# A change to a kernel

A Trainium2 kernel in raw Bass. Each change is traced through the code before it is run; then its result is given, and at the end why.

## The inputs

From the reference program:

~~~python
kernel_name = 'mk_adaln_d2_jaxref_r8_059e0f'
~~~

The reference program's inputs, by name, type and shape:

~~~text
L0_attn_x: float32 [1, 2048, 128]
L0_attn_norm_g: float32 [128]
L0_attn_norm_b: float32 [128]
L0_attn_qw: float32 [128, 128]
L0_attn_kw: float32 [128, 128]
L0_attn_vw: float32 [128, 128]
L0_attn_ow: float32 [128, 128]
L0_attn_ob: float32 [128]
L0_attn_ffn_norm_g: float32 [128]
L0_attn_ffn_norm_b: float32 [128]
L0_attn_w1: float32 [256, 128]
L0_attn_b1: float32 [256]
L0_attn_w2: float32 [128, 256]
L0_attn_b2: float32 [128]
L0_ffn_w_router: float32 [128, 8]
L0_ffn_w1: float32 [8, 128, 512]
L0_ffn_b1: float32 [8, 512]
L0_ffn_w2: float32 [8, 512, 128]
L0_ffn_b2: float32 [8, 128]
L0_c: float32 [1, 128]
L0_wmod: float32 [128, 768]
L1_attn_W_in: float32 [512, 128]
L1_attn_conv_w: float32 [256, 1, 4]
L1_attn_conv_b: float32 [256]
L1_attn_A_log: float32 [256, 16]
L1_attn_W_dt: float32 [256, 64]
L1_attn_b_dt: float32 [256]
L1_attn_W_B: float32 [16, 128]
L1_attn_W_C: float32 [16, 128]
L1_attn_W_out: float32 [128, 256]
L1_ffn_w_freq_real: float32 [128, 128]
L1_ffn_w_freq_imag: float32 [128, 128]
L1_ffn_bias: float32 [128]
L1_c: float32 [1, 128]
L1_wmod: float32 [128, 768]
~~~

## The kernel

This version passes the check below. Parts that the changes do not touch are left out, as marked.

~~~python
from contextlib import ExitStack
import numpy as np
import concourse.bass as bass
from concourse import mybir
ALU = mybir.AluOpType
ACT = mybir.ActivationFunctionType
AX = mybir.AxisListType
F32 = mybir.dt.float32
F32R = mybir.dt.float32r
BF16 = mybir.dt.bfloat16
P = 128
T = 2048
D = 128
TC = 512
NC = T // TC
NJ = TC // P
HEADS = 16
DH = D // HEADS
E = 8
HID = 512
NK = HID // P
NG = 6
NS = 16
DI = 256
ND = DI // P
TAPS = 4
RANK = 64
EPS = 1e-5
NP = NS // 2
NR = DH // 2
NCB = 4
AHEAD = 13
HALO = TAPS - 1
WIDTHS = [512, 512, 512, 512]
NL = len(WIDTHS)
# ... lines 36 to 39 left out
def build(nc, a, out):
    ctx = ExitStack()
    with ctx:
# ... lines 43 to 49 left out
        ident = sb("ident", [P, P])
        later = sb("later", [P, E, E + 1])
        sel = sb("sel", [96, 2 * NS], BF16)
        w_router = sb("w_router", [P, E])
# ... lines 54 to 57 left out
        b_e2 = sb("b_e2", [P, NJ, P])
        w_in = sb("w_in", [P, 4, P])
        w_cx = sb("w_cx", [P, ND, TAPS, P])
        w_dt = sb("w_dt", [P, ND, P])
        w_bc = sb("w_bc", [P, 96])
        w_out = sb("w_out", [P, ND, P])
        a_neg = sb("a_neg", [P, ND, NS])
        w_fft = sb("w_fft", [P, P])
        bias_row = sb("bias_row", [P, P])
        mods = sb("mods", [P, 8])
        gates = sb("gates", [P, 4, P])
        mhalf = sb("mhalf", [P, NJ])
        X = sb("X", [P, NC * NJ, D])
# ... lines 71 to 76 left out
        ln_x = sb("ln_x", [P, NJ, D])
        wts = sb("wts", [P, NL, P])
        wT = sb("wT", [P, P])
# ... lines 80 to 117 left out
        S = sbe("S", [P, DH, TC])
# ... lines 119 to 128 left out
        h2T = sb("h2T", [P, TC])
        h2h = sb("h2h", [P, NL, TC], F32R)
        h2l = sb("h2l", [P, NL, TC], F32R)
        h3T = sb("h3T", [P, HALO + TC])
        h4T = h3T[:, HALO:HALO + TC]
# ... lines 134 to 145 left out
        BCf = sb("BCf", [96, 2, TC])
        y2 = sb("y2", [P, ND, TC])
        cmp_ = y2[:, 1, :].rearrange("p (k t i j) -> p k t i j", k=2, t=NJ, i=E)
        gz = sb("gz", [P, 2 * ND, TC])
        xc = sb("xc", [P, ND, TC])
# ... lines 151 to 156 left out
        pO, pY0, pY1, pB = (ps(n) for n in ("pO", "pY0", "pY1", "pB"))
        pH01 = ctx.enter_context(nc.psum_tensor("pH01", [P, 2, TC], F32))
        pH0, pH1 = pH = [pH01[:, 0, :], pH01[:, 1, :]]
        pCT = ctx.enter_context(nc.psum_tensor("pCT", [P, 2, TC], F32))
        pC, pQ = pCT[:, 0, :], pCT[:, 1, :]
        pY = [pY0, pY1]
        pT = pH1
        pU = pCT
        def j4(ap):
            return ap.rearrange("p (j d) -> p j d", j=NJ)
        def half_of(t, c):
            return t[:, ND * (c % 2):ND * (c % 2) + ND, 0:WIDTHS[c]]
        def blocks(c):
            return WIDTHS[c] // P
        def rows_of(t, c):
            first = sum(WIDTHS[:c]) // P
            return t[:, first:first + blocks(c), :]
        def tokens(bank, c):
            return bank[:, 0:WIDTHS[c]].rearrange("p (j d) -> p j d", d=P)
        def alone(p):
            return p >= ALONE
        def totals(p):
            return (p + 2) // 2 if not alone(p) else ALONE // 2 + p + 1 - ALONE
        def col(n):
            return cols[:, COL[n]:COL[n] + 1]
        names = """ld_small ld_attn ld_ffn ld_moe ld_mam
# ... lines 183 to 188 left out
            moe_rt moe_lg moe_ex moe_w moe_wt moe_wts moe_bias moe_xb moe_h moe_g moe_g2 moe_acc
            mam_hist mam_xp mam_zp mam_gz mam_dtp mam_bc mam_bcs mam_xc mam_dt mam_u
            mam_st0 mam_st mam_cd mam_bB mam_ub mam_dA mam_sc mam_z mam_zs mam_zq mam_y mam_y2 mam_o mam_x
            fft_o fft_b fft_x vec_chain act_chain pool_chain out_done""".split()
        s = {n: sem(n) for n in names}
        ld_x = [sem(f"ld_x{c}") for c in range(NC)]
        mam_c = [sem(f"mam_c{i}") for i in range(NCB)]
        NSM, NAT, NFF, NMO, NMA = 6, 2, 2, 5, 10
# ... lines 197 to 229 stand in the diff
            sp.dma_start(cols[:, :], a["cols"]).then_inc(s["ld_small"], 16)
            xv = a["x"].rearrange("(c j p) d -> c p j d", c=NC, j=NJ)
            for c in range(NC):
                sp.dma_start(X[:, c * NJ:(c + 1) * NJ, :], xv[c]).then_inc(ld_x[c], 16)
                if c == 0:
                    sp.dma_start(ident[:, :], a["ident"]).then_inc(s["ld_small"], 16)
# ... lines 236 to 239 left out
            sp.dma_start(w_router[:, :], a["w_router"]).then_inc(s["ld_moe"], 16)
# ... lines 241 to 243 left out
            sp.dma_start(b_e2[:, :, :], a["b_e2"]).then_inc(s["ld_moe"], 16)
# ... lines 245 to 249 left out
            def store(c):
                sp.wait_ge(s["fft_x"], c + 1)
                sp.dma_start(rows_of(ov, c), outb[:, 0:blocks(c), :]).then_inc(s["out_done"], 16)
            for c in range(NL):
                w = WIDTHS[c]
                sp.wait_ge(s["mam_bcs"], c + 1)
                sp.dma_start(c_rows[c][:, 0:w], BCf[NS:2 * NS, c % 2, 0:w]).then_inc(s["mam_cd"], 16)
                sp.wait_ge(s["mam_cd"], 16 * (c + 1))
                for k in range(NP):
# ... lines 259 to 261 left out
                    rows = c_rows[c:c + 1, 2 * k:2 * k + 2, 0:w].to_broadcast([P, 2, w])
                    q = p % NCB
                    sp.dma_start(Crow[:, 2 * q:2 * q + 2, 0:w], rows).then_inc(mam_c[q], 16)
# ... lines 265 to 267 left out
            sp.wait_ge(s["out_done"], 16 * NL)
        @block.gpsimd
        def _(pool):
# ... lines 271 to 275 left out
            L = [0]
            def ln(c):
                J = blocks(c)
                pool.wait_ge(s["ln_stats"], L[0] + 1)
                pool.wait_ge(s["ln_xn"], L[0])
                pool.tensor_scalar(ln_nm[:, 0:J], ln_mv[:, 0:J, 0], -1.0, None, ALU.mult)
                link(pool.tensor_scalar(ln_ve[:, 0:J], ln_mv[:, 0:J, 1], EPS, None, ALU.add))
                link(pool.tensor_tensor(ln_rs[:, 0:J], ln_ve[:, 0:J], mhalf[:, 0:J], ALU.pow))
                pool.tensor_tensor(ln_nb[:, 0:J], ln_nm[:, 0:J], ln_rs[:, 0:J], ALU.mult).then_inc(s["ln_rstd"], 1)
                L[0] += 1
# ... lines 286 to 289 left out
            def output(p, o):
                m, w = 2 * p + o, WIDTHS[p // NP]
                h = slice(2 * (p % 2), 2 * (p % 2) + 2)
                if o == 0:
                    Z = Zev[:, h, 0:w]
                    if p >= 2:
                        pool.wait_ge(s["mam_y" if alone(p - 2) else "mam_zs"], totals(p - 2) if alone(p - 2) else p - 1)
                elif alone(p):
                    Z = ZS[:, h, 0:w]
                    pool.wait_ge(s["mam_y"], totals(p - 2))
                else:
                    Z = Zod[:, :, 0:w]
                    if p:
                        pool.wait_ge(s["mam_zs"], p)
                if o == 0:
                    pool.wait_ge(mam_c[p % NCB], 16 * (p // NCB + 1))
                pool.wait_ge(s["mam_sc"], 2 * m + 2)
                pool.tensor_tensor(Z, Hs[:, 2 * o:2 * o + 2, 0:w],
                                   Crow[:, 2 * (p % NCB) + o:2 * (p % NCB) + o + 1, 0:w].to_broadcast([P, ND, w]),
                                   ALU.mult).then_inc(s["mam_z"], 1)
                done["mam_z"] = m + 1
            def pair(p):
                h, w = slice(2 * (p % 2), 2 * (p % 2) + 2), WIDTHS[p // NP]
                pool.wait_ge(s["mam_z"], 2 * p + 2)
                if p >= 2 and p % 2 == 0:
                    pool.wait_ge(s["mam_y"], p // 2)
                elif p >= 2:
                    pool.wait_ge(s["mam_zq"], p // 2)
                pool.tensor_tensor(ZS[:, h, 0:w], Zev[:, h, 0:w], Zod[:, :, 0:w], ALU.add).then_inc(s["mam_zs"], 1)
                done["mam_zs"] = p + 1
                if p % 2:
                    pool.wait_ge(s["mam_zs"], p + 1)
                    pool.tensor_tensor(ZS[:, 0:ND, 0:w], ZS[:, 0:ND, 0:w], ZS[:, ND:2 * ND, 0:w],
                                       ALU.add).then_inc(s["mam_zq"], 1)
                    done["mam_zq"] = p // 2 + 1
# ... lines 325 to 350 left out
            for d in range(ND):
                pool.tensor_tensor(w_cx[:, d, :, :], w_cx[:, d, :, :], w_in[:, d:d + 1, :].to_broadcast([P, TAPS, P]),
                                   ALU.mult).then_inc(s["conv_w"], 1)
            for c in range(NC):
                for r in range(NR):
# ... lines 356 to 360 left out
                    pool.tensor_tensor(ZA[:, :, :], Qsb[:, 2 * (R % 2):2 * (R % 2) + 2, :], S[:, 2 * r:2 * r + 2, :],
                                       ALU.mult).then_inc(s["att_zo"], 1)
# ... lines 363 to 365 left out
                    pool.tensor_tensor(ZAs[:, R % 2, :], ZA[:, 0, :], ZA[:, 1, :], ALU.add).then_inc(s["att_zs"], 1)
# ... lines 367 to 372 left out
            pool.tensor_tensor(w_out[:, :, :], w_out[:, :, :], gates[:, 2:3, :].to_broadcast([P, ND, P]),
                               ALU.mult).then_inc(s["set_pool"], 1)
            def bias(c):
                if c:
                    pool.wait_ge(s["out_done"], 16 * c)
                pool.wait_ge(s["mam_x"], c + 1)
                J = blocks(c)
                pool.tensor_tensor(outb[:, 0:J, :], rows_of(X, c), bias_row[:, None, :].to_broadcast([P, J, D]),
                                   ALU.add).then_inc(s["fft_b"], 1)
            def route(c):
                w = WIDTHS[c]
                pool.wait_ge(s["h2_hi"], c + 1)
                pool.wait_ge(s["ln_evac"], E0[c])
                pool.tensor_tensor(h2l[:, c, 0:w], h2T[:, 0:w], h2h[:, c, 0:w].bitcast(F32),
                                   ALU.subtract).then_inc(s["h2_lo"], 1)
                done["h2_lo"] = c + 1
            def rows(c):
                w = WIDTHS[c]
                st, bc = ST[:, c % 2, 0:w], BCf[:, c % 2, 0:w]
                pool.wait_ge(s["mam_st0"], c + 1)
                pool.wait_ge(s["ln_rstd"], L[0])
                for name, count in done.items():
                    if count:
                        pool.wait_ge(s[name], count)
                link(pool.tensor_tensor(st[32:64, :], bc[32:64, :], st[32:64, :], ALU.subtract))
                link(pool.tensor_tensor(P1[64:96, 0:w], bc[64:96, :], st[64:96, :], ALU.subtract))
# ... lines 399 to 418 stand in the diff
            L = [0]
            def link(ins):
# ... lines 421 to 423 left out
            def sig(ins, name, count):
                ins.then_inc(s[name], 1)
                vec.wait_ge(s[name], count)
            def ln_stats(c):
                Xc = rows_of(X, c)
                vec.wait_ge(s["ln_rstd"], L[0])
# ... lines 430 to 435 left out
                ins.then_inc(s["ln_stats"], 1)
            def gn(g, gamma, beta):
                link(vec.bn_aggr(gn_mv[:, :], gn_st[:, :, :].rearrange("p c k -> p (c k)")))
                vec.tensor_copy(gn_me[:, 0:1], gn_mv[:, 0:1])
                vec.scalar_tensor_tensor(gn_me[:, 1:2], gn_mv[:, 0:1], gn_mv[:, 0:1], gn_mv[:, 1:2],
                                         ALU.mult, ALU.add).then_inc(s["gn_m"], 1)
# ... lines 442 to 445 left out
                vec.tensor_scalar(gn_ve[:, :], gn_ve[:, :], -1.0, EPS, ALU.mult, ALU.add).then_inc(s["gn_v"], 1)
# ... lines 447 to 450 left out
                vec.tensor_scalar(gn_sb[:, 1:2], gn_sb[:, 1:2], -1.0, None, ALU.mult).then_inc(s["gn_ready"], 1)
            def ln0_stats(c):
# ... lines 453 to 458 left out
                ins.then_inc(s["ln_stats"], 1)
# ... lines 460 to 511 left out
                sig(vec.scalar_tensor_tensor(hT[:, c, :], att_t[:, :], col("ob"), hT[:, c, :], ALU.add, ALU.add),
                    "att_x2", c + 1)
# ... lines 514 to 542 left out
            vec.tensor_copy(g_freq[:, 1, :], pH1[:, 0:P]).then_inc(s["fr_sb"], 1)
# ... lines 544 to 546 left out
            vec.scalar_tensor_tensor(w_fft[:, :], pH0[:, 0:P], 1.0 / D, gates[:, 3, :], ALU.mult, ALU.mult).then_inc(s["fft_w"], 1)
            vec.wait_ge(s["exp_A"], 1)
            vec.tensor_scalar(a_neg[:, :, :], a_neg[:, :, :], -1.0, None, ALU.mult).then_inc(s["neg_A"], 1)
            def ffn_x1(c):
                vec.wait_ge(s["ffn_tok"], c + 1)
                Xc = X[:, c * NJ:(c + 1) * NJ, :]
                sig(vec.tensor_tensor(Xc, Xc, j4([pB, pC][c % 2][:, :]), ALU.add), "ffn_x1", c + 1)
            for c in range(NC):
# ... lines 555 to 557 left out
                vec.scalar_tensor_tensor(x3T[:, c % 2, :], pY[c % 2][:, :], col("b2"), hT[:, c, :], ALU.add,
                                         ALU.add).then_inc(s["ffn_x3"], 1)
                if c:
                    ffn_x1(c - 1)
# ... lines 562 to 571 stand in the diff
                link(vec.tensor_reduce(mx, logits, AX.X, ALU.max))
                vec.tensor_tensor(lg[:, 0:J, :], logits, over(mx), ALU.subtract).then_inc(s["moe_lg"], 1)
                vec.wait_ge(s["moe_ex"], c + 1)
                link(vec.tensor_reduce(sm, ex[:, 0:J, :], AX.X, ALU.add))
                link(vec.reciprocal(rs, sm))
                link(vec.tensor_tensor(pr[:, 0:J, :], ex[:, 0:J, :], over(rs), ALU.mult))
                full = [P, J, E, E]
                G, M = cmp_[:, 0, 0:J, :, :], cmp_[:, 1, 0:J, :, :]
                link(vec.tensor_tensor(G, pr[:, 0:J, None, :].to_broadcast(full), pr[:, 0:J, :, None].to_broadcast(full), ALU.is_gt))
                link(vec.tensor_tensor(M, G, later[:, None, :, 0:E].to_broadcast(full), ALU.mult))
                link(vec.tensor_tensor(G, M, M.rearrange("p t i j -> p t j i"), ALU.subtract))
                link(vec.tensor_reduce(rank[:, 0:J, :], G, AX.X, ALU.add))
# ... lines 584 to 593 stand in the diff
                for j in range(blocks(c)):
                    Xj = rows_of(X, c)[:, j, :]
                    ins = vec.scalar_tensor_tensor(Xj, pO[:, j * P:(j + 1) * P], wts[:, c, j * E + e:j * E + e + 1], Xj,
                                                   ALU.mult, ALU.add)
                sig(ins, "moe_acc", g + 1)
            def step(c):
                d_ = half_of(dt, c)
# ... lines 601 to 618 stand in the diff
                    vec.wait_ge(s["mam_z"], m - 1)
                for d in range(ND):
                    vec.tensor_tensor_scan(Hs[:, 2 * o + d, 0:w], dA[:, 4 * (p % 2) + 2 * o + d, 0:w], pU[:, d, 0:w],
                                           HL[:, d, n:n + 1] if c else 0.0, ALU.mult, ALU.add).then_inc(s["mam_sc"], 1)
                vec.wait_ge(s["mam_sc"], 2 * m + 2)
                if c + 1 < NL:
                    vec.tensor_reduce(HL[:, :, n], Hs[:, 2 * o:2 * o + 2, w - 1:w], AX.X, ALU.max)
            def gate(c):
# ... lines 627 to 654 stand in the diff
            L = [0]
            A = [NC]
# ... lines 657 to 662 left out
            act.dma_start(bias_row[:, :], a["fft_bias"].to_broadcast([P, P])).then_inc(s["ld_small"], 16)
            act.dma_start(w_mod[:, 1, :], a["w_mod1"]).then_inc(s["ld_small"], 16)
            act.wait_ge(s["ld_small"], 16 * NSM)
            nc.scalar.activation(silu_c[:, :], cols[:, COL["c0"]:COL["c0"] + 2], ACT.Silu).then_inc(s["silu_c_ready"], 1)
            def ln_apply(c):
                act.wait_ge(s["ln_rstd"], A[0] + 1)
                act.wait_ge(s["ln_tr"], A[0])
                for j in range(blocks(c)):
                    ins = nc.scalar.activation(ln_x[:, j, :], rows_of(X, c)[:, j, :], ACT.Identity,
# ... lines 672 to 686 stand in the diff
            for c in range(NC):
                act.wait_ge(s["ln_tr"], c + 1)
                nc.scalar.activation(hT[:, c, :], pCT[:, c % 2, :], ACT.Identity, bias=mods[:, 0:1],
                                     scale=mods[:, 1:2]).then_inc(s["ln_evac"], 1)
            L[0] = NC
# ... lines 692 to 697 left out
            def qk_parts(c):
                for k in range(2):
# ... lines 700 to 702 left out
                    nc.scalar.copy(qk_hi[:, 2 * (c % 2) + k, :], pY[k][:, :]).then_inc(s["att_hi"], 1)
# ... lines 704 to 707 left out
            def spread(c):
                for k in range(2):
# ... lines 710 to 712 left out
                    nc.scalar.copy(rb[:, 2 * (c % 2) + k, :], pY[k][:, :]).then_inc(s["att_rbs"], 1)
# ... lines 714 to 718 left out
            for c in range(NC):
                for r in range(NR):
# ... lines 721 to 724 left out
                    nc.scalar.copy(Qsb[:, 2 * (R % 2):2 * (R % 2) + 2, :], pCT[:, :, :]).then_inc(s["att_qs"], 1)
# ... lines 726 to 732 left out
                nc.scalar.copy(w_e1h[:, part, :], w_e1[:, part, :]).then_inc(s["w_hi"], 1)
# ... lines 734 to 737 left out
            for c in range(NC):
                if c + 1 < NC:
                    xn_of(1, c + 1)
                for m in range(2):
                    act.wait_ge(s["ffn_h"], 2 * c + m + 1)
                    if c >= 2:
                        act.wait_ge(s["ffn_o"], c - 1)
                    nc.scalar.activation(h1[:, 2 * (c % 2) + m, :], pH[m][:, :], ACT.Silu,
# ... lines 746 to 784 stand in the diff
                    e, w = g % E, WIDTHS[g // E]
                    act.wait_ge(s["moe_h"], n + 1)
                    if n >= NG:
                        act.wait_ge(s["moe_g2"], n - NG + 1)
                    nc.scalar.activation(gel[:, n % NG, 0:w], pH[n % 2][:, 0:w], ACT.Gelu_apprx_tanh,
                                         bias=b_e1[:, NK * e + k:NK * e + k + 1]).then_inc(s["moe_g"], 1)
            def decays(p):
                c, k = divmod(p, NP)
                if k == 0:
                    act.wait_ge(s["mam_dt"], 2 * c + 2)
                if p >= 2:
                    act.wait_ge(s["mam_sc"], 4 * (p - 1))
                for r in range(4):
# ... lines 798 to 830 stand in the diff
            L = [0]
            held = {}
            def use(bank, free, count):
# ... lines 834 to 844 stand in the diff
                pe.wait_ge(s["gn_m"], g + 1)
                mm(pO[:, 0:2], group_avg[:, :], gn_me[:, :], start=True, stop=True).then_inc(s["gn_mm"], 1)
            pe.wait_ge(s["ld_small"], 16 * NSM)
            pe.wait_ge(s["set_cb"], 2)
            for l in range(2):
                def wm(k):
                    return w_mod[:, l, k * P:(k + 1) * P]
                for i, k in enumerate((0, 1, 3, 4)):
# ... lines 853 to 856 left out
            for c in range(NC):
                if c == 1:
                    pe.wait_ge(s["set_dve"], 1)
                if c >= 2:
                    pe.wait_ge(s["ln_evac"], c - 1)
# ... lines 862 to 871 left out
            def qkv(c):
# ... lines 873 to 875 left out
                for k in range(2):
                    mm(pY[k][:, :], w_qkv[:, k, :], xn[:, c % 2, :], start=True, stop=True).then_inc(s["att_qkv"], 1)
            def v_part(c):
                if c:
                    pe.wait_ge(s["att_vp"], c)
                mm(pB[:, :], w_qkv[:, 2, :], xn[:, c % 2, :], start=True, stop=True).then_inc(s["att_qkv"], 1)
# ... lines 882 to 934 left out
            for k in range(2):
                mm(pH[k][:, 0:P], w_freq[:, k, :], dft[:, 0, :], start=True, stop=False)
                mm(pH[k][:, 0:P], w_freq[:, 1 - k, :], dft[:, 1 + k, :], start=False, stop=True).then_inc(s["fr_mm"], 1)
# ... lines 938 to 940 left out
            mm(pH0[:, 0:P], g_freq[:, 1, :], dft[:, 2, :], start=False, stop=True).then_inc(s["fft_mm"], 1)
# ... lines 942 to 952 left out
            for c in range(NC):
                pe.wait_ge(s["xn_ready"], NC + c + 1)
                for m in range(2):
# ... lines 956 to 959 left out
                    mm(pH[m][:, :], w_f1[:, m, :], xn[:, c % 2, :], start=True, stop=True).then_inc(s["ffn_h"], 1)
                if c:
                    ffn_tok(c - 1)
                for m in range(2):
                    pe.wait_ge(s["ffn_silu"], 2 * c + m + 1)
                    if m == 0 and c >= 2:
# ... lines 966 to 989 stand in the diff
                use(n % 2, "moe_g", n + 1)
                c, part, w = g // E, slice(k * P, (k + 1) * P), WIDTHS[g // E]
                if k == 0 and g % E == 0:
                    pe.wait_ge(s["h2_lo"], g // E + 1)
                if k == 0 and g < E and g % (E // NC) == 0:
                    pe.wait_ge(s["set_pool"], 5 + 2 * (g // (E // NC)))
                mm(pH[n % 2][:, 0:w], w_e1h[:, g % E, part], h2h[:, c, 0:w], start=True, stop=False)
                mm(pH[n % 2][:, 0:w], w_e1h[:, g % E, part], h2l[:, c, 0:w], start=False, stop=False)
                mm(pH[n % 2][:, 0:w], w_e1l[:, g % E, part], h2h[:, c, 0:w], start=False, stop=True).then_inc(s["moe_h"], 1)
            def down(g, k):
                n = NK * g + k
                if k == 0 and g:
                    pe.wait_ge(s["moe_acc"], g)
                pe.wait_ge(s["moe_g"], n + 1)
                J = blocks(g // E)
                for j in range(J):
# ... lines 1006 to 1048 stand in the diff
                if n == 0:
                    pe.wait_ge(s["mam_st"], c + 1)
# ... lines 1051 to 1057 stand in the diff
                h, w = 2 * (p % 2), WIDTHS[c]
                if alone(p):
                    for o, Z in ((0, Zev), (1, ZS)):
                        pe.wait_ge(s["mam_z"], 2 * p + o + 1)
                        for d in range(ND):
                            ins = mm(pY[d][:, 0:w], ident[:, :], Z[:, h + d, 0:w], start=(k == 0 and o == 0),
                                     stop=(k == NP - 1 and o == 1))
                else:
                    if p % 2 == 0:
                        return
                    pe.wait_ge(s["mam_zq"], p // 2 + 1)
# ... lines 1069 to 1101 stand in the diff
    dft = np.stack([np.cos(turn), np.sin(turn), -np.sin(turn)], 1).astype(np.float32)
    group = (n[:, None] // DH == n[None, :] // DH).astype(np.float32) / DH
    later = np.concatenate([np.arange(E)[None, :] > np.arange(E)[:, None], 2 - np.arange(E)[:, None]], 1)
    later = np.ascontiguousarray(np.broadcast_to(later.astype(np.float32), (P, E, E + 1)))
    m = np.arange(96) % 32
    part_row = (m[:, None] == np.arange(2 * NS)[None, :]).astype(np.float32)
# ... lines 1108 to 1110 left out
def kernel(**inputs):
# ... lines 1112 to 1117 left out
    def rows(w, n):
        return w.reshape(n, P, -1).transpose(1, 0, 2)
# ... lines 1120 to 1129 left out
    w_dt = np.zeros((P, DI), np.float32)
    w_dt[:RANK] = v["L1_attn_W_dt"].T
    b_e2 = np.zeros((P, NJ, P), np.float32)
# ... lines 1133 to 1144 left out
        "w_in": tiles(v["L1_attn_W_in"].T, 4), "w_dt": tiles(w_dt, ND),
# ... lines 1146 to 1159 left out
~~~

## The check

Each version is built for the chip and then run in the instruction-level simulator with its race detector on. The run must end, and the outputs must be finite and agree with the reference within bounds. A version can fail by a data race, a semaphore race, a deadlock, NaN or inf, wrong values, a read of memory that it has not written, or a refusal by the build. The simulator fills memory that was never written with NaN and refuses most reads of bytes that still belong to an earlier tile.

## Change 1, to the kernel above

~~~diff
--- before.py
+++ after.py
@@ -197,33 +197,35 @@
         c_rows = nc.dram_tensor("c_rows", (NL, NS, TC), F32).ap()
         block = ctx.enter_context(nc.Block())
         def later_stages():
-            def inner(p, o):
-                c, at = p // NP, 2 * (p % NP) + o
+            def inner(p):
+                c, k = divmod(p, NP)
                 tail, front = c - 1, c + 1
                 plan = []
                 if 0 <= tail:
-                    plan += [(2, "gate", tail), (3, "project", tail), (3, "ln_stats", tail), (4, "ln_apply", tail),
-                             (4, "bias", tail), (5, "ln_turn", tail, 2), (6, "fft", tail)]
+                    plan += [(0, "end", "gate", tail), (1, "A", "project", tail), (1, "mid", "ln_stats", tail),
+                             (2, "apply", "ln_apply", tail), (2, "end", "bias", tail), (3, "A", "ln_turn", tail, 2),
+                             (4, "A", "fft", tail)]
                 if 0 <= front < NL:
-                    plan += [(8, "ln_stats", front), (9, "ln_apply", front), (10, "ln_turn", front, 1), (10, "rows", front),
-                             (11, "dt_part", front, 0), (11, "dt_part", front, 1), (12, "x_part", front, 0),
-                             (13, "x_part", front, 1), (14, "step", front), (15, "z_part", front, 0), (15, "z_part", front, 1)]
+                    plan += [(3, "mid", "ln_stats", front), (4, "apply", "ln_apply", front), (4, "C", "ln_turn", front, 1),
+                             (5, "A", "rows", front), (5, "B", "dt_part", front, 0), (6, "A", "dt_part", front, 1),
+                             (6, "B", "x_part", front, 0), (7, "A", "x_part", front, 1), (7, "B", "z_part", front, 0),
+                             (7, "end", "step", front)]
+                if 0 <= c < NL:
+                    plan += [(0, "A", "z_part", c, 1)]
                 for q in range(1, NL):
-                    first = 2 * p + o + 2 * AHEAD - 6 * q + 5
-                    plan += [(at - first + i, *stage, q) for i, stage in enumerate(
-                        (("ln_stats",), ("ln_apply",), ("ln_turn0",), ("route",), ("turn",), ("weigh",)))]
-                return [stage for when, *stage in plan if when == at]
-            yield from [("route", 0), ("turn", 0), ("weigh", 0)]
+                    at = k - (p + AHEAD - 3 * (q - 1))
+                    plan += [(at, "mid", "ln_stats", q), (at, "apply", "ln_apply", q), (at + 1, "A", "ln_turn", q, 0),
+                             (at + 1, "B", "route", q), (at + 2, "A", "turn", q), (at + 2, "B", "weigh", q)]
+                return [stage for when, *stage in plan if when == k]
+            for stage in (("B", "route", 0), ("B", "turn", 0), ("B", "weigh", 0)):
+                yield (None, [stage])
             for p in range(-AHEAD, NL * NP):
-                for o in range(2):
-                    yield ("half", p, o, [(n, *k) if n != "ln_turn0" else ("ln_turn", *k, 0) for n, *k in inner(p, o)])
+                yield (p, inner(p))
             last = NL - 1
-            yield from [("total", NL * NP - 1), ("gate", last), ("project", last), ("bias", last), ("ln_stats", last),
-                        ("ln_apply", last), ("ln_turn", last, 2), ("fft", last)]
-        def all_stages():
-            for stage, *k in later_stages():
-                yield from k[2] if stage == "half" else [(stage, *k)]
-        turns = [(0, 0)] + [(k[0], c) for stage, c, *k in all_stages() if stage == "ln_turn"]
+            for stage in (("A", "total", NL * NP - 1), ("end", "gate", last), ("A", "project", last), ("end", "bias", last),
+                          ("mid", "ln_stats", last), ("apply", "ln_apply", last), ("A", "ln_turn", last, 2), ("A", "fft", last)):
+                yield (None, [stage])
+        turns = [(0, 0)] + [(k[0], c) for _, stages in later_stages() for at, stage, c, *k in stages if stage == "ln_turn"]
         E0, E1, E2 = ({c: NC + i + 1 for i, (which, c) in enumerate(turns) if which == n} for n in range(3))
         @block.sync
         def _(sp):
@@ -399,20 +401,15 @@
                 link(pool.tensor_tensor(bc[64:96, :], bc[64:96, :], st[64:96, :], ALU.subtract))
                 pool.tensor_tensor(st[64:96, :], bc[64:96, :], P1[64:96, 0:w], ALU.subtract).then_inc(s["mam_st"], 1)
                 pool.wait_ge(s["mam_st"], c + 1)
-            def run(stages):
-                for stage, c, *k in stages:
+            for p, stages in later_stages():
+                if p is not None and p >= 0:
+                    output(p, 0)
+                    output(p, 1)
+                    if not alone(p):
+                        pair(p)
+                for at, stage, c, *k in stages:
                     if stage in ("ln_stats", "rows", "route", "bias"):
                         {"ln_stats": ln, "rows": rows, "route": route, "bias": bias}[stage](c)
-            for stage, *k in later_stages():
-                if stage == "half":
-                    p, o, stages = k
-                    if p >= 0:
-                        output(p, o)
-                        if o and not alone(p):
-                            pair(p)
-                    run(stages)
-                else:
-                    run([(stage, *k)])
         @block.vector
         def _(vec):
             chain = [0]
@@ -562,10 +559,10 @@
                 if c == 1:
                     ln_stats(0)
             ffn_x1(NC - 1)
-            def route(c):
+            def route(c, b):
                 J = blocks(c)
                 vec.wait_ge(s["moe_rt"], c + 1)
-                logits = pT[:, 0:J * E].rearrange("p (j e) -> p j e", j=J)
+                logits = pH[b][:, 0:J * E].rearrange("p (j e) -> p j e", j=J)
                 mx, sm, rs = (s4[:, k, 0:J] for k in range(3))
                 def over(v):
                     return v[:, :, None].to_broadcast([P, J, E])
@@ -584,10 +581,10 @@
                 link(vec.tensor_tensor(rank[:, 0:J, :], rank[:, 0:J, :], later[:, None, :, E].to_broadcast([P, J, E]), ALU.is_lt))
                 sig(vec.tensor_tensor(wts[:, c, 0:J * E].rearrange("p (t e) -> p t e", e=E), rank[:, 0:J, :], pr[:, 0:J, :],
                                       ALU.mult), "moe_w", c + 1)
-            def weigh(c):
+            def weigh(c, b):
                 vec.wait_ge(s["moe_bias"], c + 1)
                 Xc = rows_of(X, c)
-                sig(vec.tensor_tensor(Xc, Xc, tokens(pT, c), ALU.add), "moe_xb", c + 1)
+                sig(vec.tensor_tensor(Xc, Xc, tokens(pH[b], c), ALU.add), "moe_xb", c + 1)
             def moe_acc(g):
                 c, e = divmod(g, E)
                 vec.wait_ge(s["moe_g2"], NK * (g + 1))
@@ -601,18 +598,16 @@
                 vec.wait_ge(s["mam_dt"], 2 * c + 2)
                 vec.wait_ge(s["mam_xc"], 2 * c + 2)
                 sig(vec.tensor_tensor(half_of(u, c), d_, xc[:, :, 0:WIDTHS[c]], ALU.mult), "mam_u", c + 1)
-            def half(p, o):
-                m = 2 * p + o
-                if p >= 0:
-                    c, k = divmod(p, NP)
-                    n, w = 2 * k + o, WIDTHS[c]
-                    vec.wait_ge(s["mam_bB"], m + 1)
-                    vec.tensor_tensor(pU[:, :, 0:w], half_of(u, c), pB[:, None, 0:w].to_broadcast([P, ND, w]),
-                                      ALU.mult).then_inc(s["mam_ub"], 1)
-                if o == 0 and 0 <= p + AHEAD - 2 < NL * E:
-                    moe_acc(p + AHEAD - 2)
-                if p < 0:
-                    return
+            def products(m):
+                p, o = divmod(m, 2)
+                c, w = p // NP, WIDTHS[p // NP]
+                vec.wait_ge(s["mam_bB"], m + 1)
+                vec.tensor_tensor(pU[:, :, 0:w], half_of(u, c), pB[:, None, 0:w].to_broadcast([P, ND, w]),
+                                  ALU.mult).then_inc(s["mam_ub"], 1)
+            def scans(m):
+                p, o = divmod(m, 2)
+                c, k = divmod(p, NP)
+                n, w = 2 * k + o, WIDTHS[c]
                 vec.wait_ge(s["mam_ub"], m + 1)
                 vec.wait_ge(s["mam_dA"], ND * (m + 1))
                 if m >= 2:
@@ -627,28 +622,38 @@
                 vec.wait_ge(s["mam_y"], totals(NP * (c + 1) - 1))
                 for d in range(ND):
                     vec.tensor_tensor(y2[:, d, 0:WIDTHS[c]], pY[d][:, 0:WIDTHS[c]], half_of(gz, c)[:, d, :], ALU.mult).then_inc(s["mam_y2"], 1)
-            def project(c):
+            def project(c, b):
                 vec.wait_ge(s["mam_o"], c + 1)
                 Xc = rows_of(X, c)
-                sig(vec.tensor_tensor(Xc, Xc, tokens(pT, c), ALU.add), "mam_x", c + 1)
-            def fft(c):
+                sig(vec.tensor_tensor(Xc, Xc, tokens(pH[b], c), ALU.add), "mam_x", c + 1)
+            def fft(c, b):
                 vec.wait_ge(s["fft_b"], c + 1)
                 vec.wait_ge(s["fft_o"], c + 1)
                 ob = outb[:, 0:blocks(c), :]
-                sig(vec.tensor_tensor(ob, tokens(pT, c), ob, ALU.add), "fft_x", c + 1)
+                sig(vec.tensor_tensor(ob, tokens(pH[b], c), ob, ALU.add), "fft_x", c + 1)
             vec.memset(h3T[:, 0:HALO], 0.0).then_inc(s["mam_hist"], 1)
-            def run(stages):
-                for stage, c, *k in stages:
-                    if stage in ("ln_stats", "route", "weigh", "step", "gate", "project", "fft"):
-                        {"ln_stats": ln_stats, "route": route, "weigh": weigh, "step": step, "gate": gate,
-                         "project": project, "fft": fft}[stage](c)
-            for stage, *k in later_stages():
-                if stage == "half":
-                    p, o, stages = k
-                    half(p, o)
-                    run(stages)
-                else:
-                    run([(stage, *k)])
+            def run(stages, last):
+                for at, stage, c, *k in stages:
+                    b = int(at == "B")
+                    if (at in ("B", "end")) != last:
+                        continue
+                    if stage in ("ln_stats", "step", "gate"):
+                        {"ln_stats": ln_stats, "step": step, "gate": gate}[stage](c)
+                    elif stage in ("route", "weigh", "project", "fft"):
+                        {"route": route, "weigh": weigh, "project": project, "fft": fft}[stage](c, b)
+            for p, stages in later_stages():
+                g = p + AHEAD if p is not None else -1
+                scan = p is not None and p >= 0
+                if scan:
+                    products(2 * p)
+                    scans(2 * p)
+                if 0 < g <= NL * E:
+                    moe_acc(g - 1)
+                run(stages, False)
+                if scan:
+                    products(2 * p + 1)
+                    scans(2 * p + 1)
+                run(stages, True)
         @block.scalar
         def _(act):
             chain = [0]
@@ -672,15 +677,15 @@
                                                bias=ln_nb[:, j:j + 1], scale=ln_rs[:, j:j + 1])
                 ins.then_inc(s["ln_xn"], 1)
                 A[0] += 1
-            def ln(dest, c, m, high=None):
+            def ln(dest, c, m, b, high=None):
                 act.wait_ge(s["ln_tr"], L[0] + 1)
                 w = WIDTHS[c]
                 if high is not None:
                     act.wait_ge(s["h2_lo"], c)
                     act.wait_ge(s["moe_rt"], c)
-                    nc.scalar.activation(high, pT[:, 0:w], ACT.Identity, bias=mods[:, m:m + 1],
+                    nc.scalar.activation(high, pH[b][:, 0:w], ACT.Identity, bias=mods[:, m:m + 1],
                                          scale=mods[:, m + 1:m + 2]).then_inc(s["h2_hi"], 1)
-                nc.scalar.activation(dest, pT[:, 0:w], ACT.Identity, bias=mods[:, m:m + 1],
+                nc.scalar.activation(dest, pH[b][:, 0:w], ACT.Identity, bias=mods[:, m:m + 1],
                                      scale=mods[:, m + 1:m + 2]).then_inc(s["ln_evac"], 1)
                 L[0] += 1
             act.wait_ge(s["set_dve"], 1)
@@ -746,39 +751,39 @@
                                          bias=col(f"b1_{m}")).then_inc(s["ffn_silu"], 1)
                 if c == 3:
                     ln_apply(0)
-                    ln(h2T[:, 0:WIDTHS[0]], 0, 2, h2h[:, 0, 0:WIDTHS[0]])
-            def route(c):
+                    ln(h2T[:, 0:WIDTHS[0]], 0, 2, 1, h2h[:, 0, 0:WIDTHS[0]])
+            def route(c, b):
                 act.wait_ge(s["moe_lg"], c + 1)
                 nc.scalar.activation(ex[:, 0:blocks(c), :], lg[:, 0:blocks(c), :], ACT.Exp).then_inc(s["moe_ex"], 1)
-            def turn(c):
+            def turn(c, b):
                 act.wait_ge(s["moe_wt"], c + 1)
-                nc.scalar.copy(wT[:, :], pT[:, P:2 * P]).then_inc(s["moe_wts"], 1)
-            def x_part(c, d):
+                nc.scalar.copy(wT[:, :], pH[b][:, P:2 * P]).then_inc(s["moe_wts"], 1)
+            def x_part(c, d, b):
                 w = WIDTHS[c]
                 act.wait_ge(s["mam_xp"], 2 * c + d + 1)
                 if c:
                     act.wait_ge(s["mam_u"], c)
-                nc.scalar.activation(xc[:, d, 0:w], pH1[:, 0:w], ACT.Silu, bias=col(f"conv_b{d}")).then_inc(s["mam_xc"], 1)
+                nc.scalar.activation(xc[:, d, 0:w], pH[b][:, 0:w], ACT.Silu, bias=col(f"conv_b{d}")).then_inc(s["mam_xc"], 1)
                 if d and c + 1 < NL:
                     nc.scalar.copy(h3T[:, 0:HALO], h3T[:, w:w + HALO]).then_inc(s["mam_hist"], 1)
-            def rows(c):
+            def rows(c, b):
                 w = WIDTHS[c]
                 act.wait_ge(s["mam_bc"], c + 1)
                 if c >= 2:
                     act.wait_ge(s["mam_cd"], 16 * (c - 1))
-                nc.scalar.copy(BCf[:, c % 2, 0:w], pT[0:96, 0:w]).then_inc(s["mam_bcs"], 1)
+                nc.scalar.copy(BCf[:, c % 2, 0:w], pH[b][0:96, 0:w]).then_inc(s["mam_bcs"], 1)
                 act.wait_ge(s["mam_bcs"], c + 1)
                 nc.scalar.copy(ST[:, c % 2, 0:w], BCf[:, c % 2, 0:w]).then_inc(s["mam_st0"], 1)
-            def dt_part(c, d):
+            def dt_part(c, d, b):
                 v_ = half_of(dt, c)
                 if c >= 2:
                     act.wait_ge(s["mam_u"], c - 1)
                 act.wait_ge(s["mam_dtp"], 2 * c + d + 1)
-                nc.scalar.activation(v_[:, d, :], pH1[:, 0:WIDTHS[c]], ACT.Softplus,
+                nc.scalar.activation(v_[:, d, :], pH[b][:, 0:WIDTHS[c]], ACT.Softplus,
                                      bias=col(f"b_dt{d}")).then_inc(s["mam_dt"], 1)
-            def z_part(c, d):
+            def z_part(c, d, b):
                 act.wait_ge(s["mam_zp"], 2 * c + d + 1)
-                nc.scalar.activation(half_of(gz, c)[:, d, :], pH1[:, 0:WIDTHS[c]], ACT.Silu).then_inc(s["mam_gz"], 1)
+                nc.scalar.activation(half_of(gz, c)[:, d, :], pH[b][:, 0:WIDTHS[c]], ACT.Silu).then_inc(s["mam_gz"], 1)
             def hidden(g, ks):
                 for k in ks:
                     n = NK * g + k
@@ -798,33 +803,25 @@
                     n = 2 * k + r // 2
                     nc.scalar.activation(dA[:, 4 * (p % 2) + r, 0:WIDTHS[c]], half_of(dt, c)[:, r % 2, :], ACT.Exp,
                                          scale=a_neg[:, r % 2, n:n + 1]).then_inc(s["mam_dA"], 1)
-            def turned(c, which):
-                ln([h2T, h4T, h4T][which][:, 0:WIDTHS[c]], c, 2 + 2 * which, None if which else h2h[:, c, 0:WIDTHS[c]])
-            def run(stages):
-                for stage, c, *k in stages:
-                    if stage in ("ln_turn", "route", "turn", "x_part", "rows", "dt_part", "z_part"):
-                        {"ln_turn": turned, "route": route, "turn": turn, "x_part": x_part, "rows": rows, "dt_part": dt_part,
-                         "z_part": z_part}[stage](c, *k)
-            def half(p, o, stages):
-                nxt = p + 1 if 0 <= p + 1 < NL * NP else None
-                moe = p + AHEAD < NL * E
-                if moe:
-                    hidden(p + AHEAD, (2 * o,))
-                run(stages)
-                if moe:
-                    hidden(p + AHEAD, (2 * o + 1,))
-                if nxt is not None and o == (nxt % NP == 0):
-                    decays(nxt)
-                for stage, c, *k in stages:
+            def turned(c, which, b):
+                ln([h2T, h4T, h4T][which][:, 0:WIDTHS[c]], c, 2 + 2 * which, b, None if which else h2h[:, c, 0:WIDTHS[c]])
+            def run(stages, places):
+                for at, stage, c, *k in stages:
+                    if at not in places:
+                        continue
                     if stage == "ln_apply":
                         ln_apply(c)
-            for stage, *k in later_stages():
-                if stage == "half":
-                    half(*k)
-                elif stage == "ln_apply":
-                    ln_apply(*k)
-                else:
-                    run([(stage, *k)])
+                    elif stage in ("ln_turn", "route", "turn", "x_part", "rows", "dt_part", "z_part"):
+                        {"ln_turn": turned, "route": route, "turn": turn, "x_part": x_part, "rows": rows, "dt_part": dt_part,
+                         "z_part": z_part}[stage](c, *k, int(at != "A"))
+            for p, stages in later_stages():
+                if p is not None and p + AHEAD < NL * E:
+                    hidden(p + AHEAD, range(NK))
+                run(stages, "AB")
+                if p is not None and 0 <= p + 1 < NL * NP:
+                    decays(p + 1)
+                run(stages, ("apply",))
+                run(stages, "C")
         @block.tensor
         def _(pe):
             mm = nc.tensor.matmul
@@ -834,11 +831,11 @@
                 if bank in held:
                     pe.wait_ge(s[held[bank][0]], held[bank][1])
                 held[bank] = (free, count)
-            def ln(c):
-                use(1, "ln_evac", L[0] + 1)
+            def ln(c, b):
+                use(b, "ln_evac", L[0] + 1)
                 pe.wait_ge(s["ln_xn"], L[0] + 1)
                 for j in range(blocks(c)):
-                    ins = nc.tensor.transpose(pT[:, j * P:(j + 1) * P], ln_x[:, j, :], ident[:, :])
+                    ins = nc.tensor.transpose(pH[b][:, j * P:(j + 1) * P], ln_x[:, j, :], ident[:, :])
                 ins.then_inc(s["ln_tr"], 1)
                 L[0] += 1
             def gn(g):
@@ -966,24 +963,26 @@
                         pe.wait_ge(s["ffn_x3"], c - 1)
                     ins = mm(pY[c % 2][:, :], w_f2[:, m, :], h1[:, 2 * (c % 2) + m, :], start=(m == 0), stop=(m == 1))
                 ins.then_inc(s["ffn_o"], 1)
-            ln(0)
+            ln(0, 1)
             ffn_tok(NC - 1)
-            def route(c):
+            def route(c, b):
                 pe.wait_ge(s["ln_evac"], E0[c])
                 if c == 0:
                     pe.wait_ge(s["ld_moe"], 16 * NMO)
                 h = h2T[:, :]
-                use(1, "moe_w", c + 1)
+                use(b, "moe_w", c + 1)
                 for j in range(blocks(c)):
-                    ins = mm(pT[:, j * E:(j + 1) * E], h[:, j * P:(j + 1) * P], w_router[:, :], start=True, stop=True)
+                    ins = mm(pH[b][:, j * E:(j + 1) * E], h[:, j * P:(j + 1) * P], w_router[:, :], start=True, stop=True)
                 ins.then_inc(s["moe_rt"], 1)
-            def turn(c):
-                use(1, "moe_wts", c + 1)
-                nc.tensor.transpose(pT[:, P:2 * P], wts[:, c, :], ident[:, :]).then_inc(s["moe_wt"], 1)
-            def weigh(c):
-                use(1, "moe_xb", c + 1)
+            def turn(c, b):
+                pe.wait_ge(s["moe_w"], c + 1)
+                use(b, "moe_wts", c + 1)
+                nc.tensor.transpose(pH[b][:, P:2 * P], wts[:, c, :], ident[:, :]).then_inc(s["moe_wt"], 1)
+            def weigh(c, b):
+                pe.wait_ge(s["moe_wts"], c + 1)
+                use(b, "moe_xb", c + 1)
                 for j in range(blocks(c)):
-                    ins = mm(pT[:, j * P:(j + 1) * P], wT[:, :], b_e2[:, j, :], start=True, stop=True)
+                    ins = mm(pH[b][:, j * P:(j + 1) * P], wT[:, :], b_e2[:, j, :], start=True, stop=True)
                 ins.then_inc(s["moe_bias"], 1)
             def up(g, k):
                 n = NK * g + k
@@ -1006,43 +1005,51 @@
                     ins = mm(pO[:, j * P:(j + 1) * P], gel[:, n % NG, j * P:(j + 1) * P], w_e2[:, NK * (g % E) + k, :],
                              start=(k == 0 and j == 0), stop=(k == NK - 1 and j == J - 1), skip_group_check=True)
                 ins.then_inc(s["moe_g2"], 1)
-            def half(p, o, stages):
+            def pair(p, stages):
                 g = p + AHEAD
-                stages = [x for x in stages if x[0] in mine]
-                if 0 <= 2 * p + o + 1 < NL * NS:
-                    row_b(2 * p + o + 1)
-                if g < NL * E:
-                    up(g, 2 * o)
-                run(stages[:1])
-                if 0 < g <= NL * E:
-                    down(g - 1, 2 * o)
-                if o and p > 0:
+                moe = g < NL * E
+                if moe:
+                    up(g, 0)
+                    up(g, 1)
+                if p >= 0:
+                    row_b(2 * p + 1)
+                if moe:
+                    up(g, 2)
+                    up(g, 3)
+                run(stages, "A")
+                if p > 0:
                     total(p - 1)
-                run(stages[1:])
-                if 0 < g <= NL * E:
-                    down(g - 1, 2 * o + 1)
-                if g < NL * E:
-                    up(g, 2 * o + 1)
-            def x_part(c, d):
+                run(stages, "B")
+                if moe:
+                    down(g, 0)
+                    down(g, 1)
+                if 0 <= 2 * p + 2 < NL * NS:
+                    row_b(2 * p + 2)
+                if moe:
+                    down(g, 2)
+                    down(g, 3)
+                run(stages, "C")
+            def x_part(c, d, b):
                 w = WIDTHS[c]
                 pe.wait_ge(s["ln_evac"], E1[c])
                 pe.wait_ge(s["mam_hist"], c + 1)
                 if c == 0:
                     pe.wait_ge(s["conv_w"], ND)
-                use(1, "mam_xc", 2 * c + d + 1)
+                use(b, "mam_xc", 2 * c + d + 1)
                 for k in range(TAPS):
-                    ins = mm(pH1[:, 0:w], w_cx[:, d, k, :], h3T[:, k:k + w], start=(k == 0), stop=(k == TAPS - 1))
+                    ins = mm(pH[b][:, 0:w], w_cx[:, d, k, :], h3T[:, k:k + w], start=(k == 0), stop=(k == TAPS - 1))
                 ins.then_inc(s["mam_xp"], 1)
-            def rows(c):
-                use(1, "mam_bcs", c + 1)
-                mm(pT[0:96, 0:WIDTHS[c]], w_bc[:, :], h4T[:, 0:WIDTHS[c]], start=True, stop=True).then_inc(s["mam_bc"], 1)
-            def dt_part(c, d):
+            def rows(c, b):
                 pe.wait_ge(s["ln_evac"], E1[c])
-                use(1, "mam_dt", 2 * c + d + 1)
-                mm(pH1[:, 0:WIDTHS[c]], w_dt[:, d, :], h4T[:, 0:WIDTHS[c]], start=True, stop=True).then_inc(s["mam_dtp"], 1)
-            def z_part(c, d):
-                use(1, "mam_gz", 2 * c + d + 1)
-                mm(pH1[:, 0:WIDTHS[c]], w_in[:, ND + d, :], h4T[:, 0:WIDTHS[c]], start=True, stop=True).then_inc(s["mam_zp"], 1)
+                use(b, "mam_bcs", c + 1)
+                mm(pH[b][0:96, 0:WIDTHS[c]], w_bc[:, :], h4T[:, 0:WIDTHS[c]], start=True, stop=True).then_inc(s["mam_bc"], 1)
+            def dt_part(c, d, b):
+                pe.wait_ge(s["ln_evac"], E1[c])
+                use(b, "mam_dt", 2 * c + d + 1)
+                mm(pH[b][:, 0:WIDTHS[c]], w_dt[:, d, :], h4T[:, 0:WIDTHS[c]], start=True, stop=True).then_inc(s["mam_dtp"], 1)
+            def z_part(c, d, b):
+                use(b, "mam_gz", 2 * c + d + 1)
+                mm(pH[b][:, 0:WIDTHS[c]], w_in[:, ND + d, :], h4T[:, 0:WIDTHS[c]], start=True, stop=True).then_inc(s["mam_zp"], 1)
             def row_b(m):
                 c, n = divmod(m, NS)
                 w = WIDTHS[c]
@@ -1051,7 +1058,7 @@
                 if m:
                     pe.wait_ge(s["mam_ub"], m)
                 mm(pB[:, 0:w], sel[:, n:n + 1].to_broadcast([96, P]), ST[:, c % 2, 0:w], start=True, stop=True).then_inc(s["mam_bB"], 1)
-            def total(p):
+            def total(p, b=None):
                 c, k = divmod(p, NP)
                 if k <= 1 and c:
                     pe.wait_ge(s["mam_y2"], 2 * c)
@@ -1069,33 +1076,33 @@
                     for d in range(ND):
                         ins = mm(pY[d][:, 0:w], ident[:, :], ZS[:, d, 0:w], start=(k == 1), stop=(k == NP - 1))
                 ins.then_inc(s["mam_y"], 1)
-            def project(c):
+            def project(c, b):
                 pe.wait_ge(s["mam_y2"], 2 * c + 2)
                 if c == 0:
                     pe.wait_ge(s["set_pool"], 4 + 2 * NC)
-                use(1, "mam_x", c + 1)
+                use(b, "mam_x", c + 1)
                 for j in range(blocks(c)):
                     for d in range(ND):
-                        ins = mm(pT[:, j * P:(j + 1) * P], y2[:, d, j * P:(j + 1) * P], w_out[:, d, :],
+                        ins = mm(pH[b][:, j * P:(j + 1) * P], y2[:, d, j * P:(j + 1) * P], w_out[:, d, :],
                                  start=(d == 0), stop=(d == 1))
                 ins.then_inc(s["mam_o"], 1)
-            def fft(c):
-                use(1, "fft_x", c + 1)
+            def fft(c, b):
+                use(b, "fft_x", c + 1)
                 pe.wait_ge(s["ln_evac"], E2[c])
                 for j in range(blocks(c)):
-                    ins = mm(pT[:, j * P:(j + 1) * P], h4T[:, j * P:(j + 1) * P], w_fft[:, :], start=True, stop=True)
+                    ins = mm(pH[b][:, j * P:(j + 1) * P], h4T[:, j * P:(j + 1) * P], w_fft[:, :], start=True, stop=True)
                 ins.then_inc(s["fft_o"], 1)
-            mine = {"ln_turn": lambda c, which: ln(c), "route": route, "turn": turn, "weigh": weigh, "x_part": x_part, "rows": rows,
-                    "dt_part": dt_part, "z_part": z_part, "total": total, "project": project, "fft": fft}
-            def run(stages):
-                for stage, *k in stages:
-                    if stage in mine:
-                        mine[stage](*k)
-            for stage, *k in later_stages():
-                if stage == "half":
-                    half(*k)
+            mine = {"ln_turn": lambda c, which, b: ln(c, b), "route": route, "turn": turn, "weigh": weigh, "x_part": x_part,
+                    "rows": rows, "dt_part": dt_part, "z_part": z_part, "total": total, "project": project, "fft": fft}
+            def run(stages, places):
+                for at, stage, *k in stages:
+                    if at in places and stage in mine:
+                        mine[stage](*k, int(at != "A"))
+            for p, stages in later_stages():
+                if p is not None:
+                    pair(p, stages)
                 else:
-                    run([(stage, *k)])
+                    run(stages, "ABC")
 def constants():
     n = np.arange(D)
     turn = 2 * np.pi * (np.outer(n, n) % D) / D
~~~

### Trace

1. Hunks in order.
- Planner: stages carry a place (A, B, C, mid, apply, end) and are yielded once per pair p; `all_stages` goes; `turns` is rebuilt.
- Pool: both outputs and `pair(p)`, then the stages.
- Vector: `half` splits into `products` and `scans`; `pT` becomes `pH[b]`.
- Scalar: `hidden` over all four k, stages A and B, `decays(p + 1)`, apply, C.
- Tensor: bank argument b in every stage; `rows`, `turn` and `weigh` gain waits; `half` becomes `pair`, `down(g)` runs in the same trip as `up(g)`.

2. Planner by hand. For q, `at == k` exactly when p = -13 + 3(q-1). So q=1 has stats/apply at p=-13, turn/route at -12, turn/weigh at -11; q=2 at -10, -9, -8; q=3 at -7, -6, -5. Experts of chunk q start at p = 8q-13, that is -5, 3, 11, all later. Front 0 has c=-1, k=3..7, p=-5..-1. No pair holds two `ln_turn` stages, and none holds more than one A, one B or one C stage. B never precedes A in a plan, so Scalar's plan order agrees with Tensor's A-then-B order. E0/E1/E2 therefore count in execution order.

3. Argument shapes and place tests. `mine[stage](*k, int(at != "A"))` gives `ln_turn` (c, which, b), `dt_part` (c, d, b), and `total` (31, 0), which `total(p, b=None)` takes. `at not in places` with the string "AB" rejects "end", "mid", "apply" and "C". The direct call `ln(h2T..., 0, 2, 1, h2h...)` matches (dest, c, m, b, high). Whether an omitted line still calls `all_stages` is not visible.

4. Does layer norm of front chunk 0 read X before all its experts are added? At p=-5, g=8, `moe_acc(7)` runs before `run(stages, False)`, which holds "mid". It waits `moe_g2` 32, given by `down(7, 3)` at p=-6. Front 1 at p=3: g-1=15, the last expert of chunk 1. Correct data on both.

5. Bank 0 is now shared by `up` and the A stages. In a trip, `up(g,2)` sets held[0] to moe_g 4g+3, and A's `use(0, ...)` waits for it; Scalar runs all of `hidden(g)` before A. B's `use(1, ...)` waits moe_g 4g+4. Next trip `up(g+1,0)` waits A's consumer and `up(g+1,1)` waits the B or C consumer. Once g reaches 32 the next A, B or C does the waiting. No second engine reaches a bank that is still held, so the PSUM collision rule of the Trainium skill's PSUM page is met.

6. Can the MoE chain lock? First trip, g=0: `hidden` waits moe_h 1..4, all from ups ahead of every down. Middle, g=10: `hidden` n=43 waits moe_g2 38, that is `down(9,1)` of the trip before. `down(10,0)` waits moe_acc 10; Vector does `moe_acc(9)` ahead of its A run, after `scans(2p)` only. Last: `moe_acc(31)` at p=19, g=32. The chain advances.

7. Mamba loop at p=8. `products(16)` waits mam_bB 17, `row_b(16)`, issued by Tensor in trip 7 after B. That needs mam_st 2; `rows(1)` ran on Pool in trip 5. `scans(16)` waits dA of `decays(8)`, done by Scalar in trip 7 after dt parts at trips 5 and 6. It also waits mam_z 15, which is `output(7,0)`. `row_b(17)` waits mam_ub 17 and comes before A, so `products(17)` is not stuck behind a stage whose consumer follows it. At p=-1 `row_b(0)` is issued; at p=31 index 64 is refused.

8. Pool now does `pair(p)` before `ln`. `pair(4)` waits mam_y 2, `total(3)` in Tensor trip 4 after A. The A stage there is at most `fft`, whose matmuls need only its bank and E2. Pool's `ln` waits a "mid" stage that Vector runs before `scans(2p+1)`, and `output(p,1)` waits those scans, which wait only mam_z 2p. Apply at trips 2 and 4 follows Pool's `ln` of trips 1 and 3. No cycle is found. C at trip 4 comes after `row_b(2p+2)`, so Vector's next trip is fed.

9. Is `h4T` overwritten early, now that banks differ? `fft(tail)` reads it in trip 4 A on bank 0; `ln_turn` 1 writes it at C via bank 1, so the old bank handover is gone. Scalar waits `ln_tr` from transposes issued after the fft matmuls. The Trainium skill's TensorE page states that matmuls start and complete in program order, so that increment covers the read. `z_part(c,1)` in trip 0 precedes the trip 3 write by the same rule, and Scalar itself waits mam_zp.

10. First reads of `h4T`: `rows` on bank 0 gains `pe.wait_ge(s["ln_evac"], E1[c])`, which the old shared bank gave. `dt_part` and `x_part` wait E1; `z_part` follows them in Tensor order. `turn` now waits moe_w for `wts`, and `weigh` waits moe_wts for `wT`. These are exactly the edges that the bank split removed.

11. `gate` shows no wait on mam_gz. Does `z_part(c,1)`, moved to trip 0 of its own chunk, reach it in order? held[0] becomes mam_gz 2c+2, and the next bank 0 use waits it: `up(g+1,0)`, or for c=3 at p=24 `project(2)` at p=25. Later `row_b` increments mam_bB, which Vector waits on; `gate(c)` comes eight trips after. Ordered by that transitive path. The other half of `gz` serves the neighbouring chunk.

12. `gate` at trip 0 "end" waits `total(8c-1)`, issued between A and B of that trip; `project` at trip 1 A waits mam_y2. Vector's "project" precedes "ln_stats" in the plan. `bias` at trip 2 waits mam_x, and `fft` at trip 4 waits fft_b. All forward.

13. `fft` moves from pair 3 to pair 4. SP's `store` waits fft_x, and its place among the Crow loads is in omitted lines. Vector's fft at pair 8c+4 needs Crow through 8c+3. A store placed before that load would lock, but the place is not shown. `P1` in `rows` is likewise defined out of sight; Pool waits every count in `done`, and `pair(p)` has consumed its temporaries by then.

14. Tail: `total(31)`, `gate`, `project`, `bias`, stats, apply, turn on bank 0, `fft` on bank 0 after ln_evac. Each engine picks its own stage from the single lists. Operands keep their old engine and memory kinds; only the bank changes.

15. Weighing: no certain fault appears. The riskiest new access is `rows` reading `h4T` on another bank than its turn, closed by `pe.wait_ge(s["ln_evac"], E1[c])`; next is the `gz` read, closed by the held mam_gz count. The residual doubt is a lock through the unseen SP store position. The forecast is a pass.

Verdict before the run: it passes the check (chance of passing: 82 in 100).

### Result

The version passed the check. It also gave the right result on a Trainium2 chip.

## Why change 1 passed

A near version failed with a data race:

~~~text
RaceCondition: Single-core race (core 0)
READ(wT) without proper synchronization with prior op WRITE(wT) which is Activation instruction #102, but this READ is only synchronized with Activation instructions through #101.
Prior Instruction I-2449 : ACT TensorCopy wait:S[moe_wt]>=2 out=[dt.float32@wT_set:[[128, 128], [1, 128]]] in=[dt.float32@pH01_set+128:[[1024, 128], [1, 128]]]  update:S[moe_wts]++1
Current Instruction I-3688 :  PE Matmult wait:S[moe_g]>=12 out=[dt.float32@pH01_set+512:[[1024, 128], [1, 128]]] in=[dt.float32@b_e2_set:[[512, 128], [1, 128]], dt.float32@wT_set:[[128, 128], [1, 128]]] start_tensor_calc=True stop_tensor_calc=True tile_size=(128, 128) tile_position=(0, 0) 
~~~

From that version to this one:

~~~diff
--- before.py
+++ after.py
@@ -976,7 +976,9 @@
                 ins.then_inc(s["moe_rt"], 1)
             def turn(c, b):
+                pe.wait_ge(s["moe_w"], c + 1)
                 use(b, "moe_wts", c + 1)
                 nc.tensor.transpose(pH[b][:, P:2 * P], wts[:, c, :], ident[:, :]).then_inc(s["moe_wt"], 1)
             def weigh(c, b):
+                pe.wait_ge(s["moe_wts"], c + 1)
                 use(b, "moe_xb", c + 1)
                 for j in range(blocks(c)):
~~~

The place where the near version broke was the router weights' path from `turn` to `weigh`. In the kernel before the change both stages took bank 1. The next `use(1, ...)` after `turn` therefore waited for the held `("moe_wts", c + 1)`, which protected both the bank and `wT`: in `weigh` itself for chunk 0, and for q>=1 in `up(g, 3)`, which Tensor issued between the two stages.

The plan now puts `turn` at A (bank 0) and `weigh` at B (bank 1). For q=1 this is p=-11, g=2. The last holder of bank 1 is `up(2, 3)`, n=11, so `use` waits only for `moe_g` 12. Scalar runs `hidden(2)` before `turn`'s copy into `wT`, so that count does not cover the copy.

The near version shows this: the Matmult waits `S[moe_g]>=12`, synchronized through Activation #101, while the `wT` write is #102, waiting `S[moe_wt]>=2`, which is chunk 1. `pe.wait_ge(s["moe_wts"], c + 1)` restores the edge.

The rule comes from code and message: a bank's wait orders that bank's users and covers another buffer only by the count that happens to be held. `pe.wait_ge(s["moe_w"], c + 1)` states the edge for `wts`, which the bank waits of the printed plan still give (`up(g, 1)` between `route` and `turn` for q>=1, `turn`'s own `use` for chunk 0); a version lacking that line alone was not run. In this version `rows` has the like edge for `h4T` in `pe.wait_ge(s["ln_evac"], E1[c])`. The passing version also ran correctly on the chip; the near version there is not run.

The trace in hindsight. Step 10 decided it: it names `moe_w`, `moe_wts` and E1 as the edges that the bank split removed, and the near version failed on the second. Its "exactly" is false for `moe_w`: by step 5's own rule, `up(g, 1)` on bank 1 waits for the held `moe_w` before the A stage `turn`, so the split did not remove that edge. Step 15 put `rows` and `gz` first and did not rank `wT`.

Step 6 is false in "after `scans(2p)` only" for g=10: p is -3, so `scan` is false and Vector runs no scans before `moe_acc(9)`. Its conclusion stands. Step 8's "which wait only mam_z 2p" is also false: `scans` waits on `mam_ub` and `mam_dA` as well, which Vector and Scalar give; `mam_z` is only the wait on Pool.

Step 13 rested on left-out lines for the store's place and for `P1`, and step 8 on the unprinted `ALONE`. The pass settles that the store position causes no lock and that no race was detected on `P1` in the simulator.

To carry over. When stages that shared one PSUM bank are split over two, list each SBUF buffer passed between them and check that an explicit wait replaces the order which the shared bank's release wait had given.
